# A change to a kernel

A Trainium2 kernel in Tile. Each change is traced through the code before it is run; then its result is given, and at the end why.

## The inputs

The reference program's inputs, by name, type and shape:

~~~text
x: float32 [2, 1024, 256]
ctx_1024: float32 [2, 77, 256]
mask_BxSxS2_ik1: int32 [2, 1024, 77]
L0_attn_Wq: float32 [256, 256]
L0_attn_Wk: float32 [256, 256]
L0_attn_Wv: float32 [256, 256]
L0_attn_rel_table: float32 [511, 16]
L0_attn_gamma: float32 [256]
L0_attn_beta: float32 [256]
L0_xattn_Wq: float32 [16, 256, 16]
L0_xattn_Wk: float32 [16, 256, 16]
L0_xattn_Wv: float32 [16, 256, 16]
L0_xattn_Wu: float32 [256, 256]
L0_xattn_bu: float32 [256]
L0_ffn_W1: float32 [8, 256, 1024]
L0_ffn_b1: float32 [8, 1024]
L0_ffn_W2: float32 [8, 1024, 256]
L0_ffn_b2: float32 [8, 256]
L0_ffn_gate_W: float32 [256, 8]
L0_ffn_shared_W: float32 [256, 256]
L0_ffn_shared_b: float32 [256]
L0_ffn_gamma: float32 [256]
L0_ffn_beta: float32 [256]
~~~

## The kernel

This version passes the check below. Parts that the changes do not touch are left out, as marked.

~~~python
from contextlib import ExitStack
import concourse.bass as bass
import concourse.tile as tile
from concourse import mybir
from concourse.masks import make_identity
from concourse._compat import with_exitstack
F32 = mybir.dt.float32
I32 = mybir.dt.int32
AF = mybir.ActivationFunctionType
ALU = mybir.AluOpType
AX = mybir.AxisListType
P = 128
B = 2
S = 1024
D = 256
H = 16
DH = 16
N = B * S
NT = N // P
QT = S // P
NG = 4
T2 = 77
E = 8
HID = 1024
NH = HID // P
LAG = 10
NP = (2 * N - E * P) // (2 * P)
NS = (2 * N + E * (P - 1)) // P
LEAST = 2 * N // P
NTE = NP + NS - 2 * NP
EB = N // P
FLAT = 510
M_TAB = 1016
@with_exitstack
def decoder_kernel(
# ... lines 36 to 52 left out
    f_b1: bass.AP,
    f_w2: bass.AP,
    f_b2: bass.AP,
    f_gate: bass.AP,
    f_sw: bass.AP,
# ... lines 58 to 61 left out
):
    nc = tc.nc
    const = ctx.enter_context(tc.tile_pool(name="const", bufs=1))
    small = ctx.enter_context(tc.tile_pool(name="small", bufs=4))
    work = ctx.enter_context(tc.tile_pool(name="work", bufs=2))
    psum = ExitStack()
    ctx.enter_context(psum)
    def banks(name, bufs):
        return psum.enter_context(tc.tile_pool(name=name, bufs=bufs, space=bass.MemoryType.PSUM))
    ring = banks("ring", 8)
    def one(name):
        return ring.tile([P, 512], F32, tag="one", name=name)
    by_dve, by_act = nc.vector.tensor_copy, nc.scalar.copy
    moments, tokens = {}, {}
    dram = ctx.enter_context(tc.tile_pool(name="dram", bufs=1, space=bass.MemoryType.DRAM))
    xnd = dram.tile([N, D], F32, name="xnd")
    pairs = dram.tile([2 * N, D], F32, name="pairs")
    xs = const.tile([P, NT, D], F32, name="xs")
    xf = x.rearrange("b s d -> (b s) d")
    outf = out.rearrange("b s d -> (b s) d")
    def load_x(c):
        nc.sync.dma_start(
            out=xs[:, 4 * c : 4 * c + 4, :],
            in_=xf[512 * c : 512 * c + 512, :].rearrange("(t p) d -> p t d", p=P),
        )
    def load_rows(src, name, cols, pool=const, eng=nc.scalar):
        t = pool.tile([P, 2, cols], F32, name=name)
        eng.dma_start(out=t, in_=src.rearrange("(kc p) f -> p kc f", p=P))
        return t
    def load_bcast(src, name, pool=const):
        t = pool.tile([P, D], F32, name=name)
        nc.sync.dma_start(out=t, in_=src.rearrange("(o d) -> o d", o=1).to_broadcast([P, D]))
        return t
    def load_heads(src, name, pool, eng):
        t = pool.tile([P, 2, H, DH], F32, name=name)
        for kc in range(2):
            eng.dma_start(
                out=t[:, kc, :, :], in_=src[:, kc * P : (kc + 1) * P, :].rearrange("h p k -> p h k")
            )
        return t.rearrange("p kc h k -> p kc (h k)")
    ident = const.tile([P, P], F32, name="ident")
    nhalf = const.tile([P, NT], F32, name="nhalf")
    xnT = const.tile([P, 2, N], F32, name="xnT")
    keep = ExitStack()
    kp = keep.enter_context(tc.tile_pool(name="keep", bufs=1))
    bias_o = kp.tile([P, B, QT, D], F32, name="bias_o")
    att = ExitStack()
    at1 = att.enter_context(tc.tile_pool(name="at1", bufs=1))
    at2 = att.enter_context(tc.tile_pool(name="at2", bufs=2))
    first = ExitStack()
    fst = first.enter_context(tc.tile_pool(name="fst", bufs=1))
    def norm_scale(mv, n, eps):
        r = small.tile([P, 4], F32, tag="rstd", name="rstd")
        nc.vector.tensor_scalar(r[:, :n], mv[:, :, 1], eps, None, ALU.add)
        nc.gpsimd.tensor_tensor(r[:, :n], r[:, :n], nhalf[:, :n], ALU.pow)
        return r
    def stats(src, n):
        st = small.tile([P, 4, 6], F32, tag="bnst", name="bnst")
        mv = small.tile([P, 4, 2], F32, tag="bnmv", name="bnmv")
        for t in range(n):
            nc.vector.bn_stats(st[:, t, :], src[:, t, :])
            nc.vector.bn_aggr(mv[:, t, :], st[:, t, :])
        return mv[:, :n, :]
    def measure(c, ts=range(4), src=None):
        if src is None:
            src = xs[:, 4 * c : 4 * c + 4, :]
        if c not in moments:
            moments[c] = (
                small.tile([P, 4, 6], F32, tag="bnst", name=f"bnst{c}"),
                small.tile([P, 4, 2], F32, tag="bnmv", name=f"bnmv{c}"),
            )
        st, mv = moments[c]
        for t in ts:
            nc.vector.bn_stats(st[:, t, :], src[:, t, :])
            nc.vector.bn_aggr(mv[:, t, :], st[:, t, :])
    def deviation(c, eps=1e-5):
        tokens[c] = norm_scale(moments[c][1], 4, eps)
    def offsets(c, live=None, dst=None):
        mv, r = moments.pop(c)[1], tokens[c]
        if live is not None:
            nc.vector.tensor_tensor(r[:, :4], r[:, :4], live, ALU.mult)
        off = small.tile([P, 4], F32, tag="off", name=f"off{c}")
        nc.vector.scalar_tensor_tensor(off, mv[:, :, 0], -1.0, r[:, :4], ALU.mult, ALU.mult)
        if dst is None:
            dst = work.tile([P, 4, D], F32, tag="xn", name="xn")
        tokens[c] = r, off, dst
    def scale(c, ts=range(4), src=None):
        r, off, xn = tokens[c]
        if src is None:
            src = xs[:, 4 * c : 4 * c + 4, :]
        for t in ts:
            nc.scalar.activation(
                xn[:, t, :], src[:, t, :], AF.Identity,
                bias=off[:, t : t + 1], scale=r[:, t : t + 1],
            )
    def turned(c, kc, copy):
        xn = tokens[c][2]
        pt = one("pxT")
        for t in range(4):
            nc.tensor.transpose(
                pt[:, t * P : (t + 1) * P], xn[:, t, kc * P : (kc + 1) * P], ident
            )
        copy(xnT[:, kc, 512 * c : 512 * c + 512], pt)
    def add_rows(c, row):
        src = xs[:, 4 * c : 4 * c + 4, :]
        nc.gpsimd.tensor_tensor(src, src, row.unsqueeze(1).to_broadcast([P, 4, D]), ALU.add)
    def affine_residual(o, dst, c, gamma, eps):
        mv = stats(o, 4)
        r = norm_scale(mv, 4, eps)
        for t in range(4):
            nc.vector.scalar_tensor_tensor(
                o[:, t, :], o[:, t, :], mv[:, t, 0:1], gamma, ALU.subtract, ALU.mult
            )
        for t in range(4):
            nc.vector.scalar_tensor_tensor(
                dst[:, t, :], o[:, t, :], r[:, t : t + 1], xs[:, 4 * c + t, :], ALU.mult, ALU.add
            )
    scrap = const.tile([P, 6048], F32, name="scrap")
    tab = scrap[:, :M_TAB]
    flat_of = at1.tile([P, 1], F32, name="flat_of")
    vaug = at1.tile([P, QT, H, 32, B], F32, name="vaug")
    own, extra, use = (
        [const.tile([P, 1], F32, name=f"{n}{i}") for i in range(2)] for n in ("own", "extra", "use")
    )
    shifts = [at1.tile([P, 4, NG, 32], F32, name=f"shift{i}") for i in range(2)]
    vx = const.tile([P, B, H, 2, DH], F32, name="vx")
    hsel = const.tile([P, 4], F32, name="hsel")
    wqk, raws = {}, {}
    ordered = tc.manual_schedule(
        engines={nc.tensor.engine, nc.vector.engine, nc.scalar.engine, nc.gpsimd.engine}
    )
    ordered.__enter__()
    make_identity(nc, ident)
    nc.gpsimd.memset(nhalf, -0.5)
    load_x(0)
    for name, src in (("wk", a_wk), ("wq", a_wq)):
        raws[name] = load_rows(src, f"{name}raw", D, fst)
    load_x(1)
    wv = load_rows(a_wv, "wv", D, fst, nc.sync)
    load_x(2)
    load_x(3)
    for a in range(8):
        nc.sync.dma_start(out=flat_of[16 * a : 16 * a + 16, :], in_=a_relT[:, FLAT : FLAT + 1])
    cx = fst.tile([P, B, D], F32, name="cx")
    for b in range(B):
        nc.sync.dma_start(out=cx[:T2, b, :], in_=context[b])
    cwk = load_heads(c_wk, "cwk", fst, nc.sync)
    cwv = load_heads(c_wv, "cwv", fst, nc.sync)
    mk = fst.tile([P, NT, T2], I32, name="mk")
    nc.sync.dma_start(out=mk, in_=mask.rearrange("b (t p) k -> p (b t) k", p=P))
    beta_a = load_bcast(a_beta, "beta_a")
    i32 = ident.rearrange("p (g r) -> p g r", r=32)
    for i in range(2):
        nc.vector.tensor_reduce(own[i], i32[:, :, DH * i : DH * i + DH], AX.XY, ALU.add)
        nc.vector.tensor_reduce(extra[i], i32[:, :, DH * (1 - i)], AX.X, ALU.add)
        nc.vector.tensor_tensor(use[i], own[i], extra[i], ALU.add)
    nc.vector.tensor_reduce(
        hsel, ident.rearrange("p (a j r) -> p j a r", a=2, j=4), AX.XY, ALU.add
    )
    nc.scalar.mul(hsel, hsel, 0.25)
# ... lines 222 to 233 left out
    def rest_of_loads():
        nc.vector.tensor_copy(tab[:, FLAT - 7 :], flat_of.to_broadcast([P, M_TAB - FLAT + 7]))
        for a in range(8):
            nc.sync.dma_start(
                out=tab[16 * a : 16 * a + 16, : FLAT + 1 - a], in_=a_relT[:, a : FLAT + 1]
            )
    def clear(kt):
        part = vaug[:, kt : kt + 2]
        for k in range(2):
            nc.gpsimd.memset(part[:, k, :, DH:, :], 0.0)
            nc.gpsimd.memset(part[:, k, :, DH, :], 1.0)
    def clear_rest():
        for m in shifts:
            nc.gpsimd.memset(m, 0.0)
        nc.gpsimd.memset(vx, 0.0)
    gamma_a = load_bcast(a_gamma, "gamma_a")
    bu = load_bcast(c_bu, "bu")
    fgw = const.tile([P, 2, E], F32, name="fgw")
    nc.sync.dma_start(out=fgw, in_=f_gate.rearrange("(kc p) f -> p kc f", p=P))
    cwq = load_heads(c_wq, "cwq", const, nc.sync)
    cwu = const.tile([P, 2, D], F32, name="cwu")
    nc.sync.dma_start(out=cwu, in_=c_wu.rearrange("(kc p) f -> p kc f", p=P))
    def scale_tokens(c):
        mv, r = moments.pop(c)[1], tokens[c]
        xn = work.tile([P, 4, D], F32, tag="xn", name="xn")
# ... lines 259 to 285 left out
    def add_values():
        nc.gpsimd.tensor_tensor(vsum, vaug[:, 0, :, 0:DH, :], vaug[:, 1, :, 0:DH, :], ALU.add)
        for kt in range(2, QT):
            nc.gpsimd.tensor_tensor(vsum, vsum, vaug[:, kt, :, 0:DH, :], ALU.add)
# ... lines 290 to 346 left out
    mb = const.tile([P, NT, T2], F32, name="mb")
    live = const.tile([P, NT], F32, name="live")
    cxT = fst.tile([P, 2, B, T2], F32, name="cxT")
    kbd = const.tile([P, 2, B, 4, T2], F32, name="kbd")
    def context_turn():
        pc = one("pc").rearrange("p (kc f) -> p kc f", kc=2)
        for kc in range(2):
            for b in range(B):
                nc.tensor.transpose(
                    pc[:, kc, b * T2 : (b + 1) * T2],
                    cx[:T2, b, kc * P : (kc + 1) * P],
                    ident[:T2, :T2],
                )
        nc.scalar.copy(cxT.rearrange("p kc b t -> p kc (b t)"), pc[:, :, : B * T2])
    def context_keys(G):
        pk = one("pk")
        for kc in range(2):
# ... lines 364 to 378 left out
        for kc in range(2):
# ... lines 380 to 391 left out
    def mask_bias():
        nc.gpsimd.tensor_scalar(mb, mk, 0, -1000000000.0, ALU.is_equal, ALU.mult)
    def find_live():
        nc.vector.tensor_reduce(live, mb, AX.X, ALU.max)
        nc.vector.tensor_scalar(live, live, 0.0, None, ALU.is_ge)
# ... lines 397 to 399 left out
    def project(w, name, j):
# ... lines 401 to 403 left out
        for kc in range(2):
# ... lines 405 to 416 left out
        for i in range(2):
            if j == 0:
                units[w, "k", i] = at2.tile([P, S], F32, tag=f"kT{i}", name=f"kT{i}_{w}")
# ... lines 420 to 424 left out
    def stream_a(n, hh):
        h, r = n // 8, n % 8
        b, g, qb = halves[h]
        if h not in largest:
            largest[h] = at2.tile([P, 4, 4, 2], F32, tag="mx", name=f"mx{h}", bufs=3)
        qt, kh = r // 2, r % 2
        s = one("sA")
        r0, q0 = 32 * hh, 512 * qb + P * qt
# ... lines 433 to 443 left out
    def find_shift(h):
        i = halves[h][1] % 2
        nc.vector.tensor_reduce(
            shifts[i][:, :, :, DH * (1 - i)], largest.pop(h), AX.X, ALU.max, negate=True
        )
    def shift_queries(h):
# ... lines 450 to 452 left out
        qh = at2.tile([P, 512], F32, tag="qB", name=f"qB{h}")
# ... lines 454 to 468 left out
    def stream_b(m, hh):
        h, kt = m // 8, m % 8
        b, g, qb = halves[h]
        r0 = 32 * hh
# ... lines 473 to 480 left out
        powers[m, hh] = atp.tile([P, 512], F32, tag="pt", name="pt")
        nc.scalar.activation(powers[m, hh], s, AF.Exp, scale=1.0 / 16.0)
    sums = {}
    def times_v(m, copy=by_act):
# ... lines 485 to 495 left out
        if kt == 0:
            sums[h] = atp.tile([P, 512], F32, tag="avs", name=f"avs{h}", bufs=2)
            copy(sums[h], av)
            return
        part = atp.tile([P, 512], F32, tag="part", name=f"part{m}", bufs=3)
        copy(part, av)
        nc.gpsimd.tensor_tensor(sums[h], sums[h], part, ALU.add)
    def collect(h):
        b, g, qb = halves[h]
        if (b, qb) not in outs:
            outs[b, qb] = kp.tile([P, 4, D], F32, tag="o", name=f"o{b}{qb}", bufs=2)
        o, avs = outs[b, qb], sums.pop(h)
        rs = small.tile([P, 4, 4], F32, tag="rs", name="rs")
# ... lines 509 to 527 left out
    acc = scrap[:, : NT * D].rearrange("p (t d) -> p t d", d=D)
    PTs, oTs = {}, {}
    def query(c, G, copy):
        pq = one("pq")
        for kc in range(2):
            nc.tensor.matmul(
                pq,
                lhsT=cwq[:, kc, P * G : P * G + P],
                rhs=xnT[:, kc, 512 * c : 512 * c + 512],
                start=(kc == 0),
                stop=(kc == 1),
            )
        copy(qxs[c % 2][:, G, :], pq)
# ... lines 541 to 556 left out
    def masked(i):
        st = sts[i % 4]
        off = mb[:, i, :].unsqueeze(1).to_broadcast([P, 4, T2])
        for k, s in enumerate(scored.pop(i)):
            nc.vector.tensor_tensor(
                st[:, 4 * k : 4 * k + 4, :], s.rearrange("p (j t) -> p j t", t=T2), off, ALU.add
            )
        maxima[i] = small.tile([P, H], F32, tag="cm", name="cm")
        nc.vector.tensor_reduce(maxima[i], st, AX.X, ALU.max)
    def less(i):
        st, cm = sts[i % 4], maxima.pop(i)
        nc.gpsimd.tensor_tensor(st, st, cm.unsqueeze(2).to_broadcast([P, H, T2]), ALU.subtract)
    def exps(i):
        nc.scalar.activation(sts[i % 4], sts[i % 4], AF.Exp)
    def sums_of(i):
        maxima[i] = small.tile([P, H], F32, tag="cs", name="cs")
        nc.vector.tensor_reduce(maxima[i], sts[i % 4], AX.X, ALU.add)
        nc.vector.reciprocal(maxima[i], maxima[i])
    def shares(i):
        st, cs = sts[i % 4], maxima.pop(i)
        nc.gpsimd.tensor_tensor(st, st, cs.unsqueeze(2).to_broadcast([P, H, T2]), ALU.mult)
    def turn(i):
        c, t = i // 4, i % 4
        if c not in PTs:
            PTs[c] = cr2.tile([P, H, 512], F32, tag="PT", name=f"PT{c}")
        st = sts[i % 4]
        for k in range(4):
            pp = one("ppT").rearrange("p (h f) -> p h f", f=P)
            for h in range(4):
                nc.tensor.transpose(pp[:T2, h, :], st[:, 4 * k + h, :], ident)
            nc.scalar.copy(PTs[c][:T2, 4 * k : 4 * k + 4, P * t : P * t + P], pp[:T2, :, :])
    def attend(c, G):
        b, PT = c // 2, PTs[c]
        if c not in oTs:
            oTs[c] = cr2.tile([P, 2, 512], F32, tag="oT", name=f"oT{c}")
# ... lines 592 to 616 left out
    def alive(c):
        return live[:, 4 * c : 4 * c + 4]
    def norm(c):
        scale(c)
        nc.sync.dma_start(
            out=xnd[512 * c : 512 * c + 512, :].rearrange("(t p) d -> p t d", p=P),
            in_=tokens[c][2],
        )
# ... lines 625 to 640 left out
    def choose(g):
        t0, t1 = groups[g]
        ts = slice(t0, t1)
        shape = [P, t1 - t0, E]
        lg = logits[:, ts, :]
        cand = cr1.tile([P, NT // 2, E], F32, tag="cand", name="cand")[:, : t1 - t0, :]
        for i in range(2):
            top, hot = tops[:, i, ts], hots[:, i, ts, :]
            best = cr1.tile([P, NT // 2], F32, tag="best", name="best")[:, : t1 - t0]
# ... lines 650 to 663 left out
    def earlier_than(g):
        t1 = groups[g][0]
        nc.vector.tensor_reduce(
            earlier, taken[:, :t1, :].rearrange("p t e -> p e t"), AX.X, ALU.add
        )
    def rank_of(g):
        t0, t1 = groups[g]
        n = t1 - t0
        prk = one("prk")[:, : n * E].rearrange("p (t e) -> p t e", e=E)
        parts = [(before, taken[:, t0:t1, :], 0)]
# ... lines 674 to 684 left out
    def place(g):
        t0, t1 = groups[g]
        prk = ranked.pop(g)
        n, ts = t1 - t0, slice(t0, t1)
        at = cr1.tile([P, NT // 2, E], F32, tag="at", name="at")[:, :n, :]
        nc.vector.tensor_tensor(at, prk, lane.unsqueeze(1).to_broadcast([P, n, E]), ALU.add)
        sel = cr1.tile([P, 2, NT // 2, E], F32, tag="sel", name="sel")[:, :, :n, :]
# ... lines 692 to 694 left out
        slot = cr1.tile([P, 2 * n], F32, tag=f"slot{n}", name="slot", bufs=2)
# ... lines 696 to 698 left out
        slot_i = cr1.tile([P, 2 * n], I32, tag=f"slot_i{n}", name="slot_i", bufs=2)
        part_i = cr1.tile([P, 2, 2 * n], I32, tag=f"part_i{n}", name="part_i", bufs=2)
        part = rt.tile([P, 2, 2 * n], F32, name=f"part{t0}")
# ... lines 702 to 706 left out
    def hots_of(c, i):
        part, t = placed[max(c - 1, 0)], 4 if c == 1 else 0
        if c not in hot:
            if c == 3:
                hot[c] = last_col, scrap[:, 4096:5120].rearrange("p (j f) -> p j f", j=8)
            else:
                hot[c] = tuple(cr1.tile([P, 8, P], F32, tag=n, name=n) for n in ("col", "row"))
# ... lines 714 to 727 left out
    def invert(c):
        col, row = hot[c]
        pin = inverted[c] = one("pin")[:, :P]
        for j in range(8):
            nc.tensor.matmul(
                pin, lhsT=col[:, j, :], rhs=row[:, j, :], start=(j == 0), stop=(j == 7)
            )
    def filled(c):
        if c == 0:
            nc.vector.tensor_copy(places, inverted[c])
        else:
            nc.vector.tensor_tensor(places, places, inverted[c], ALU.add)
# ... lines 740 to 795 left out
        def on(job, *args):
            return lambda: job(outs[divmod(c, 2)], *args)
        def half(o, u, other, op):
            o2 = o[:, 2 * u : 2 * u + 2, :]
            nc.gpsimd.tensor_tensor(*other(o2, u), op)
        def times_gamma(o2, u):
            return o2, o2, gamma_a.unsqueeze(1).to_broadcast([P, 2, D])
        def plus_x(o2, u):
            x2 = xs[:, 4 * c + 2 * u : 4 * c + 2 * u + 2, :]
            return x2, x2, o2
# ... lines 806 to 840 left out
    for n in range(steps + 1):
# ... lines 842 to 845 left out
        if n == 9:
            first.close()
            atp = att.enter_context(tc.tile_pool(name="atp", bufs=12))
# ... lines 849 to 864 left out
    def out_of(h):
        b, g, qb = halves[h]
        return 2 * b + qb, outs[b, qb]
    def o_stats(h):
        c, o = out_of(h)
        measure(("o", c), range(4), o)
    def o_dev(h):
        deviation(("o", out_of(h)[0]), 1e-3)
    def o_gamma(h):
        c, o = out_of(h)
        mv = moments.pop(("o", c))[1]
        for t in range(4):
            nc.vector.scalar_tensor_tensor(
                o[:, t, :], o[:, t, :], mv[:, t, 0:1], gamma_a, ALU.subtract, ALU.mult
            )
    def o_add(h):
        c, o = out_of(h)
        r = tokens.pop(("o", c))
        for t in range(4):
            x1 = xs[:, 4 * c + t, :]
            nc.vector.scalar_tensor_tensor(x1, o[:, t, :], r[:, t : t + 1], x1, ALU.mult, ALU.add)
    def exps_b(m):
        for stream, hh in turns:
            if stream == "b":
                stream_b(m, hh)
    by = by_act, by_dve
# ... lines 891 to 950 left out
    rt = ctx.enter_context(tc.tile_pool(name="rt", bufs=1))
    fsw = load_rows(f_sw, "fsw", D, rt, nc.sync)
    fsb = load_bcast(f_sb, "fsb", rt)
    b1 = rt.tile([E, HID], F32, name="b1")
    nc.sync.dma_start(out=b1, in_=f_b1)
    logits = rt.tile([P, NT, E], F32, name="logits")
    hots = rt.tile([P, 2, NT, E], F32, name="hots")
    tops = rt.tile([P, 2, NT], F32, name="tops")
    taken = rt.tile([P, NT, E], F32, name="taken")
    earlier = rt.tile([P, E], F32, name="earlier")
    places = rt.tile([P, P], F32, name="places")
    nta = rt.tile([P, 2, 4 + E], F32, name="nta")
    ntb = rt.tile([P, 2, 4 + E], F32, name="ntb")
    twos = rt.tile([P, 1 + E], F32, name="twos")
    share2 = rt.tile([P, E + 1], F32, name="share2")
    last_col = rt.tile([P, 8, P], F32, name="last_col")
    def number(name, pattern, base, mult, shape):
        i = rt.tile(shape, I32, name=f"{name}_i")
        f = rt.tile(shape, F32, name=name)
        def fill():
            nc.gpsimd.iota(i, pattern=pattern, base=base, channel_multiplier=mult)
            nc.gpsimd.tensor_copy(f, i)
        constants.append(fill)
        return f
    constants = []
    ones = rt.tile([P, P], F32, name="ones")
    before = rt.tile([P, P], F32, name="before")
    euler = rt.tile([P, NT], F32, name="euler")
    def triangle():
        nc.gpsimd.affine_select(
            out=before, in_=ones, compare_op=ALU.is_gt, fill=0.0, base=0,
            pattern=[[1, P]], channel_multiplier=-1,
        )
    def zeros():
        nc.gpsimd.memset(euler, 2.718281828459045)
        for t in (nta, ntb, twos, share2):
            nc.gpsimd.memset(t, 0.0)
    rank = number("rank", [[-1, E]], E, 0, [P, E])
    iota_p = number("iota_p", [[1, P]], 0, 0, [P, P])
    row_no = number("row_no", [[0, 1]], 0, 1, [P, 1])
    lane = number("lane", [[N, E]], 0, 0, [P, E])
    thresh = number("thresh", [[P, EB]], 0, 0, [P, EB])
    slot_no = number("slot_no", [[1, NS]], 0, 0, [P, NS])
    pair_no = number("pair_no", [[N, 2], [P, NT]], 1, 1, [P, 2, NT])
    constants += [lambda: nc.gpsimd.memset(ones, 1.0), triangle, zeros]
    crossing = ExitStack()
    cr2 = crossing.enter_context(tc.tile_pool(name="cr2", bufs=2))
    cr1 = crossing.enter_context(tc.tile_pool(name="cr1", bufs=2))
    sts.append(cr2.tile([P, H, T2], F32, name="st3", bufs=1))
    filled_to = rt.tile([P, E, EB], F32, name="filled_to")
    spare = rt.tile([P, 2, E], F32, name="spare")
    ends = rt.tile([P, E], F32, name="ends")
    past = rt.tile([P, NTE, E], F32, name="past")
    over = rt.tile([P, NTE, E], F32, name="over")
    skipped = rt.tile([P, NTE], F32, name="skipped")
    column = rt.tile([P, NS], F32, name="column")
    pick = rt.tile([P, NS], F32, name="pick")
    owner = rt.tile([P, NTE], F32, name="owner")
    owner_i = rt.tile([P, NTE], I32, name="owner_i")
    count_i = rt.tile([P, 1], I32, name="count_i")
    pair = rt.tile([P, NS], F32, name="pair")
    to_row = rt.tile([P, NS], I32, name="to_row")
    from_row = rt.tile([P, NS], I32, name="from_row")
    mine = rt.tile([E, NTE], F32, name="mine")
    b1s = rt.tile([P, NTE, NH], F32, name="b1s")
    held, weights = {}, {}
    def totals():
        pcn = held["pcn"] = one("pcn")[:, :E]
        for k, rhs in enumerate([earlier] + [taken[:, t, :] for t in range(*groups[2])]):
            nc.tensor.matmul(pcn, lhsT=ones, rhs=rhs, start=(k == 0), stop=(k == 4))
    def owners():
        nc.vector.tensor_tensor(
            filled_to,
            held["pcn"].unsqueeze(2).to_broadcast([P, E, EB]),
            thresh.unsqueeze(1).to_broadcast([P, E, EB]),
            ALU.is_gt,
        )
        nc.vector.tensor_reduce(nta[:, 0, 4:], filled_to, AX.X, ALU.add)
        nc.vector.tensor_reduce(nta[:, 1, 4:], filled_to[:, :, 1::2], AX.X, ALU.add)
        nc.vector.tensor_scalar(spare[:, 1, :], nta[:, 0, 4:], -1.0, float(EB), ALU.mult, ALU.add)
        src, dst = nta, ntb
        for k in (1, 2, 4):
# ... lines 1033 to 1036 left out
        nc.vector.tensor_scalar(
            twos[:, 1:], src[:, 1, 4:], 2.0, float(2 * NP), ALU.mult, ALU.min
        )
        nc.vector.tensor_tensor(ends, src[:, 0, 4:], twos[:, 1:], ALU.subtract)
        nc.vector.tensor_tensor(share2[:, :E], twos[:, 1:], twos[:, :E], ALU.subtract)
        for ts, to, no in (
            (slice(0, NP), twos[:, 1:], slot_no[:, 0 : 2 * NP : 2]),
            (slice(NP, NTE), ends, slot_no[:, : NTE - NP]),
        ):
            shape = [P, ts.stop - ts.start, E]
            nc.vector.tensor_tensor(
                past[:, ts, :],
                to.unsqueeze(1).to_broadcast(shape),
                no.unsqueeze(2).to_broadcast(shape),
                ALU.is_le,
            )
        nc.vector.tensor_reduce(owner, past, AX.X, ALU.add)
        nc.vector.tensor_scalar(owner, owner, float(E - 1), None, ALU.min)
        nc.vector.tensor_copy(owner_i, owner)
        nc.vector.tensor_scalar(
            spare[:, 0, :], share2[:, :E], -1.0, float(EB), ALU.mult, ALU.add
        )
        nc.vector.tensor_tensor(spare[:, 1, :], spare[:, 1, :], share2[:, 1:], ALU.add)
        for k, ts in enumerate((slice(0, NP), slice(NP, NTE))):
            nc.vector.tensor_tensor(
                over[:, ts, :],
                past[:, ts, :],
                spare[:, k, :].unsqueeze(1).to_broadcast([P, ts.stop - ts.start, E]),
                ALU.mult,
            )
        nc.vector.tensor_reduce(skipped, over, AX.X, ALU.add)
        nc.vector.tensor_tensor(
            column[:, : 2 * NP].rearrange("p (i k) -> p i k", k=2),
            slot_no[:, : 2 * NP].rearrange("p (i k) -> p i k", k=2),
            skipped[:, :NP].unsqueeze(2).to_broadcast([P, NP, 2]),
            ALU.add,
        )
# ... lines 1074 to 1076 left out
        )
        nc.vector.tensor_scalar(pick, column, row_no[:, 0:1], None, ALU.is_equal)
        nc.vector.tensor_copy(count_i, ends[:, E - 1 : E])
    def pick_columns():
        held["ppk"] = one("ppk")[:, :NS]
        nc.tensor.matmul(held["ppk"], lhsT=places, rhs=pick, start=True, stop=True)
    def rows():
        ppk = held["ppk"]
        nc.vector.tensor_scalar(pair, ppk, 0.0, float(2 * N + 1), ALU.is_equal, ALU.mult)
        nc.vector.scalar_tensor_tensor(pair, pair, -1.0, ppk, ALU.add, ALU.add)
        nc.vector.tensor_copy(to_row, pair)
        nc.vector.tensor_scalar(from_row, to_row, N - 1, None, ALU.bitwise_and)
    def biases():
        nc.vector.tensor_scalar(mine, owner[:E, :], row_no[:E, 0:1], None, ALU.is_equal)
        pb1 = one("pb1")[:, : NTE * NH].rearrange("p (i h) -> p i h", h=NH)
        for h in range(NH):
            nc.tensor.matmul(
                pb1[:, :, h], lhsT=b1[:, h * P : (h + 1) * P], rhs=mine, start=True, stop=True
            )
        nc.vector.tensor_copy(b1s, pb1)
    work_of.update(
        constant=lambda k: constants[k](),
        turn=turn,
        attend=attend,
        output=output,
        stats=lambda c, u: measure(c, (2 * u, 2 * u + 1)),
        dev=deviation,
        off=offsets,
        norm=norm,
        flip=lambda c, kc, e: turned(c, kc, by[e]),
# ... lines 1107 to 1120 left out
    )
    todo.pop(0)
    while todo[0] != "weights":
        name, *args = todo.pop(0).split(":")
        work_of[name](*map(int, args))
    crossing.close()
    wmoe = ctx.enter_context(tc.tile_pool(name="wmoe", bufs=1))
    w1s = [wmoe.tile([P, 2, HID], F32, name=f"w1_{k}") for k in range(3)]
    w2s = [wmoe.tile([P, NH, D], F32, name=f"w2_{k}") for k in range(3)]
    with tc.tile_pool(name="ff1", bufs=1) as ff1, ExitStack() as later:
        b2s = [ff1.tile([P, D], F32, name=f"b2_{k}") for k in range(3)]
        gamma_f = load_bcast(f_gamma, "gamma_f")
        beta_f = load_bcast(f_beta, "beta_f")
        def fetch_weights(i):
            e = nc.sync.value_load(owner_i[0:1, i : i + 1], min_val=0, max_val=E - 1)
            w1, w2, b2 = w1s[i % 3], w2s[i % 3], b2s[i % 3]
            nc.sync.dma_start(
                out=w1, in_=f_w1[bass.ds(e, 1)].rearrange("o (kc p) f -> p (o kc) f", p=P)
            )
            nc.sync.dma_start(
                out=w2, in_=f_w2[bass.ds(e, 1)].rearrange("o (hc p) f -> p (o hc) f", p=P)
            )
            nc.sync.dma_start(out=b2, in_=f_b2[bass.ds(e, 1)].to_broadcast([P, D]))
            return w1, (w2, b2)
        weights = {i: fetch_weights(i) for i in range(2)}
        for name, *args in (word.split(":") for word in todo[1:]):
            work_of[name](*map(int, args))
        ordered.__exit__(None, None, None)
        psum.close()
        ps2, ps1 = banks("ps2", 3), banks("ps1", 2)
        def big(name):
            return ps2.tile([P, 2, 512], F32, tag="big", name=name)
        def two(name):
            return ps1.tile([P, 512], F32, tag="one", name=name)
        wts = ff1.tile([P, 2, NT], F32, name="wts")
        def weigh():
            w0, w1 = wts[:, 0, :], wts[:, 1, :]
            nc.vector.tensor_tensor(w1, tops[:, 1, :], tops[:, 0, :], ALU.subtract)
            nc.gpsimd.tensor_tensor(w1, euler, w1, ALU.pow)
            nc.vector.tensor_scalar(w0, w1, 1.0, None, ALU.add)
            nc.vector.reciprocal(w0, w0)
            nc.vector.tensor_tensor(w1, w1, w0, ALU.mult)
        def finish_shared(c):
            a4 = acc[:, 4 * c : 4 * c + 4, :]
            nc.gpsimd.tensor_tensor(a4, a4, fsb.unsqueeze(1).to_broadcast([P, 4, D]), ALU.add)
            with tc.issue_after(hidden[c + 1].ins):
                nc.scalar.activation(a4, a4, AF.Gelu)
            nc.vector.tensor_scalar(a4, a4, 0.5, None, ALU.mult)
        ff2 = later.enter_context(tc.tile_pool(name="ff2", bufs=1))
        xgs = [ff2.tile([P, 2, D], F32, name=f"xg_{k}") for k in range(3)]
        xgTs = [ff2.tile([P, 2, 2 * P], F32, name=f"xgT_{k}") for k in range(2)]
        hTs = [ff2.tile([P, NH, 2 * P], F32, name=f"hT_{k}") for k in range(2)]
        ys = [ff2.tile([P, 2, D], F32, name=f"y_{k}") for k in range(2)]
        fetched, hidden = {}, {}
        def blocks(i):
            return [2 * i, 2 * i + 1] if i < NP else [NP + i]
        def fetch(i):
            w1, w2b2 = weights.pop(i) if i in weights else fetch_weights(i)
            xg = xgs[i % 3]
            for s, k in enumerate(blocks(i)):
                fetched[i] = nc.gpsimd.indirect_dma_start(
                    out=xg[:, s, :],
                    out_offset=None,
                    in_=xnd[:, :],
                    in_offset=bass.IndirectOffsetOnAxis(
                        ap=from_row[:, k : k + 1], axis=0
                    ),
                )
            return w1, w2b2, xg
        def first_layer(i, w1, xg):
            n = len(blocks(i))
            cols = n * P
            px = two("px")[:, : 2 * cols].rearrange("p (kc f) -> p kc f", kc=2)
            for kc in range(2):
                for s in range(n):
                    nc.tensor.transpose(
                        px[:, kc, s * P : (s + 1) * P], xg[:, s, kc * P : (kc + 1) * P], ident
                    )
            xgT, hT = xgTs[i % 2][:, :, :cols], hTs[i % 2][:, :, :cols]
            nc.vector.tensor_copy(xgT, px)
            group = 8 // n
            for hc in range(NH):
                if hc % group == 0:
                    ph = big("ph").rearrange("p a (h f) -> p (a h) f", f=cols)
                for kc in range(2):
                    nc.tensor.matmul(
                        ph[:, hc % group, :],
                        lhsT=w1[:, kc, hc * P : (hc + 1) * P],
                        rhs=xgT[:, kc, :],
                        start=(kc == 0),
                        stop=(kc == 1),
                    )
                hidden[i] = nc.scalar.activation(
                    hT[:, hc, :], ph[:, hc % group, :], AF.Gelu, bias=b1s[:, i, hc : hc + 1]
                )
            return hT
        def second_layer(i, w2b2, hT):
            w2, b2 = w2b2
            po = two("po2").rearrange("p (s f) -> p s f", s=2)
            y = ys[i % 2]
            n = len(blocks(i))
            for s in range(n):
                for hc in range(NH):
                    nc.tensor.matmul(
                        po[:, s, :],
                        lhsT=hT[:, hc, s * P : (s + 1) * P],
                        rhs=w2[:, hc, :],
                        start=(hc == 0),
                        stop=(hc == NH - 1),
                    )
            nc.vector.tensor_tensor(
                y[:, :n, :], po[:, :n, :], b2.unsqueeze(1).to_broadcast([P, n, D]), ALU.add
            )
            for s, k in enumerate(blocks(i)):
                nc.gpsimd.indirect_dma_start(
                    out=pairs[:, :],
                    out_offset=bass.IndirectOffsetOnAxis(ap=to_row[:, k : k + 1], axis=0),
                    in_=y[:, s, :],
                    in_offset=None,
                    bounds_check=2 * N - 1,
                    oob_is_err=False,
                )
        def tiles(todo, last, got, behind):
            for i in range(*todo):
                w1, w2, xg = got.pop(i)
                hT = first_layer(i, w1, xg)
                if behind is not None:
                    second_layer(*behind)
                if i + 2 < last:
                    got[i + 2] = fetch(i + 2)
                    if i in asides:
                        with tc.issue_after(fetched[i + 2].ins):
                            asides.pop(i)()
                behind = (i, w2, hT)
            return behind
        always = NP + LEAST - 2 * NP
        got = {0: fetch(0), 1: fetch(1)}
        asides = {9: weigh}
        for c in range(4):
            asides[1 + c] = lambda c=c: finish_shared(c)
            asides[5 + c] = lambda c=c: add_rows(c, beta_f)
        behind = tiles((0, 2), always + 2, got, None)
        behind = tiles((2, always), always + 2, got, behind)
        count = nc.values_load(count_i[0:1, 0:1], min_val=always - NP, max_val=NTE - NP)
        def rest(upto):
            second_layer(*tiles((always, upto), upto, dict(got), behind))
        with ExitStack() as otherwise:
            for upto in range(always + 2, NTE + 1):
                if upto == NTE:
                    rest(upto)
                else:
                    with tc.If(count <= upto - NP) as cmp:
                        rest(upto)
                    otherwise.enter_context(cmp.Else())
        land = [w.rearrange("p a f -> p (a f)") for w in w1s + w2s]
        yts = {}
        for c in range(4):
            for i in range(2):
                yt = land[c][:, 4 * D * i : 4 * D * (i + 1)].rearrange("p (t d) -> p t d", d=D)
                r0 = N * i + 512 * c
                (nc.sync, nc.scalar)[i].dma_start(
                    out=yt, in_=pairs[r0 : r0 + 512, :].rearrange("(t p) d -> p t d", p=P)
                )
                yts[c, i] = yt
        for c in range(4):
            a4 = acc[:, 4 * c : 4 * c + 4, :]
            for t in range(4):
                for i in range(2):
                    nc.vector.scalar_tensor_tensor(
                        a4[:, t, :], yts[c, i][:, t, :], wts[:, i, 4 * c + t : 4 * c + t + 1],
                        a4[:, t, :], ALU.mult, ALU.add,
                    )
            if c == 3:
                affine_residual(a4, a4, c, gamma_f, 1e-5)
            else:
                mv = stats(a4, 4)
                r = norm_scale(mv, 4, 1e-5)
                off = small.tile([P, 4], F32, tag="off", name="off")
                nc.vector.scalar_tensor_tensor(
                    off, mv[:, :, 0], -1.0, r[:, :4], ALU.mult, ALU.mult
                )
                for t in range(4):
                    nc.scalar.activation(
                        a4[:, t, :], a4[:, t, :], AF.Identity,
                        bias=off[:, t : t + 1], scale=r[:, t : t + 1],
                    )
                nc.gpsimd.tensor_tensor(
                    a4, a4, gamma_f.unsqueeze(1).to_broadcast([P, 4, D]), ALU.mult
                )
                nc.gpsimd.tensor_tensor(a4, a4, xs[:, 4 * c : 4 * c + 4, :], ALU.add)
            nc.sync.dma_start(
                out=outf[512 * c : 512 * c + 512, :].rearrange("(t p) d -> p t d", p=P), in_=a4
            )
_INS = [
    "x", "ctx_1024", "mask_BxSxS2_ik1", "L0_attn_Wq", "L0_attn_Wk", "L0_attn_Wv",
    "L0_attn_rel_table", "L0_attn_gamma", "L0_attn_beta", "L0_xattn_Wq", "L0_xattn_Wk",
# ... lines 1317 to 1320 left out
def kernel(**inputs):
# ... lines 1322 to 1325 left out
    from concourse.bass_utils import run_bass_kernel_spmd as _run
    nc = _bacc.Bacc("TRN2", target_bir_lowering=False, num_devices=1)
    arrays, args = {}, []
    for name in _INS:
# ... lines 1330 to 1334 left out
        args.append(
            nc.dram_tensor(
# ... lines 1337 to 1339 left out
    args.append(nc.dram_tensor("out_0_dram", (B, S, D), F32, kind="ExternalOutput").ap())
    with _tile.TileContext(nc) as tc:
        decoder_kernel(tc, *args)
    r = _run(nc, [arrays], core_ids=[0])
    return r.results[0]["out_0_dram"]
~~~

## The check

Each version is built for the chip and then run in the instruction-level simulator with its race detector on. The run must end, and the outputs must be finite and agree with the reference within bounds. A version can fail by a data race, a semaphore race, a deadlock, NaN or inf, wrong values, a read of memory that it has not written, or a refusal by the build. The simulator fills memory that was never written with NaN and refuses most reads of bytes that still belong to an earlier tile. Tile gives a tile its slot at its first write; tiles of one tag take their slots in the order in which the code first writes them, while other ready work may be reordered; a deadlock over slots is found when the kernel is built.

## Change 1, to the kernel above

~~~diff
--- before.py
+++ after.py
@@ -75,6 +75,7 @@
     moments, tokens = {}, {}
     dram = ctx.enter_context(tc.tile_pool(name="dram", bufs=1, space=bass.MemoryType.DRAM))
     xnd = dram.tile([N, D], F32, name="xnd")
+    landed = dram.tile([1, 2, 1], F32, name="landed")
     pairs = dram.tile([2 * N, D], F32, name="pairs")
     xs = const.tile([P, NT, D], F32, name="xs")
     xf = x.rearrange("b s d -> (b s) d")
@@ -176,7 +177,7 @@
             nc.vector.scalar_tensor_tensor(
                 dst[:, t, :], o[:, t, :], r[:, t : t + 1], xs[:, 4 * c + t, :], ALU.mult, ALU.add
             )
-    scrap = const.tile([P, 6048], F32, name="scrap")
+    scrap = const.tile([P, 6144], F32, name="scrap")
     tab = scrap[:, :M_TAB]
     flat_of = at1.tile([P, 1], F32, name="flat_of")
     vaug = at1.tile([P, QT, H, 32, B], F32, name="vaug")
@@ -991,7 +992,7 @@
     lane = number("lane", [[N, E]], 0, 0, [P, E])
     thresh = number("thresh", [[P, EB]], 0, 0, [P, EB])
     slot_no = number("slot_no", [[1, NS]], 0, 0, [P, NS])
-    pair_no = number("pair_no", [[N, 2], [P, NT]], 1, 1, [P, 2, NT])
+    pair_no = number("pair_no", [[N, 2], [P, NT]], 2 * N, 1, [P, 2, NT])
     constants += [lambda: nc.gpsimd.memset(ones, 1.0), triangle, zeros]
     crossing = ExitStack()
     cr2 = crossing.enter_context(tc.tile_pool(name="cr2", bufs=2))
@@ -1008,7 +1009,7 @@
     owner = rt.tile([P, NTE], F32, name="owner")
     owner_i = rt.tile([P, NTE], I32, name="owner_i")
     count_i = rt.tile([P, 1], I32, name="count_i")
-    pair = rt.tile([P, NS], F32, name="pair")
+    pair = rt.tile([P, NS], I32, name="pair")
     to_row = rt.tile([P, NS], I32, name="to_row")
     from_row = rt.tile([P, NS], I32, name="from_row")
     mine = rt.tile([E, NTE], F32, name="mine")
@@ -1081,11 +1082,9 @@
         held["ppk"] = one("ppk")[:, :NS]
         nc.tensor.matmul(held["ppk"], lhsT=places, rhs=pick, start=True, stop=True)
     def rows():
-        ppk = held["ppk"]
-        nc.vector.tensor_scalar(pair, ppk, 0.0, float(2 * N + 1), ALU.is_equal, ALU.mult)
-        nc.vector.scalar_tensor_tensor(pair, pair, -1.0, ppk, ALU.add, ALU.add)
-        nc.vector.tensor_copy(to_row, pair)
-        nc.vector.tensor_scalar(from_row, to_row, N - 1, None, ALU.bitwise_and)
+        nc.vector.tensor_copy(pair, held["ppk"])
+        nc.vector.tensor_scalar(from_row, pair, N - 1, None, ALU.bitwise_and)
+        nc.vector.tensor_scalar(to_row, pair, 2 * N, None, ALU.bitwise_xor)
     def biases():
         nc.vector.tensor_scalar(mine, owner[:E, :], row_no[:E, 0:1], None, ALU.is_equal)
         pb1 = one("pb1")[:, : NTE * NH].rearrange("p (i h) -> p i h", h=NH)
@@ -1127,22 +1126,30 @@
     wmoe = ctx.enter_context(tc.tile_pool(name="wmoe", bufs=1))
     w1s = [wmoe.tile([P, 2, HID], F32, name=f"w1_{k}") for k in range(3)]
     w2s = [wmoe.tile([P, NH, D], F32, name=f"w2_{k}") for k in range(3)]
+    spot = xnT.rearrange("p kc n -> p (kc n)")
+    w1s.append(spot[:, :N].rearrange("p (kc f) -> p kc f", kc=2))
+    w2s.append(spot[:, N:].rearrange("p (hc f) -> p hc f", hc=NH))
     with tc.tile_pool(name="ff1", bufs=1) as ff1, ExitStack() as later:
-        b2s = [ff1.tile([P, D], F32, name=f"b2_{k}") for k in range(3)]
+        b2s = [ff1.tile([P, D], F32, name=f"b2_{k}") for k in range(4)]
         gamma_f = load_bcast(f_gamma, "gamma_f")
         beta_f = load_bcast(f_beta, "beta_f")
-        def fetch_weights(i):
+        def fetch_weights(i, parts=2):
             e = nc.sync.value_load(owner_i[0:1, i : i + 1], min_val=0, max_val=E - 1)
-            w1, w2, b2 = w1s[i % 3], w2s[i % 3], b2s[i % 3]
+            w1, w2, b2 = w1s[i % 4], w2s[i % 4], b2s[i % 4]
             nc.sync.dma_start(
                 out=w1, in_=f_w1[bass.ds(e, 1)].rearrange("o (kc p) f -> p (o kc) f", p=P)
             )
-            nc.sync.dma_start(
-                out=w2, in_=f_w2[bass.ds(e, 1)].rearrange("o (hc p) f -> p (o hc) f", p=P)
-            )
-            nc.sync.dma_start(out=b2, in_=f_b2[bass.ds(e, 1)].to_broadcast([P, D]))
+            def second():
+                nc.sync.dma_start(
+                    out=w2, in_=f_w2[bass.ds(e, 1)].rearrange("o (hc p) f -> p (o hc) f", p=P)
+                )
+                nc.sync.dma_start(out=b2, in_=f_b2[bass.ds(e, 1)].to_broadcast([P, D]))
+            if parts == 1:
+                return w1, (w2, b2), second
+            second()
             return w1, (w2, b2)
-        weights = {i: fetch_weights(i) for i in range(2)}
+        *first_set, second_of_0 = fetch_weights(0, 1)
+        weights = {0: tuple(first_set)}
         for name, *args in (word.split(":") for word in todo[1:]):
             work_of[name](*map(int, args))
         ordered.__exit__(None, None, None)
@@ -1166,6 +1173,20 @@
             with tc.issue_after(hidden[c + 1].ins):
                 nc.scalar.activation(a4, a4, AF.Gelu)
             nc.vector.tensor_scalar(a4, a4, 0.5, None, ALU.mult)
+        diag = [
+            scrap[:, NT * D :].rearrange("p (t f) -> p t f", f=P),
+            ff1.tile([P, NT, P], F32, name="diag"),
+        ]
+        def weight(i, t):
+            return diag[i][:, t, :]
+        made = []
+        def spread(c):
+            made[:] = [None]
+            for t in range(4 * c, 4 * c + 4):
+                for i in range(2):
+                    made[0] = nc.vector.tensor_scalar(
+                        weight(i, t), ident, wts[:, i, t : t + 1], None, ALU.mult
+                    )
         ff2 = later.enter_context(tc.tile_pool(name="ff2", bufs=1))
         xgs = [ff2.tile([P, 2, D], F32, name=f"xg_{k}") for k in range(3)]
         xgTs = [ff2.tile([P, 2, 2 * P], F32, name=f"xgT_{k}") for k in range(2)]
@@ -1175,7 +1196,6 @@
         def blocks(i):
             return [2 * i, 2 * i + 1] if i < NP else [NP + i]
         def fetch(i):
-            w1, w2b2 = weights.pop(i) if i in weights else fetch_weights(i)
             xg = xgs[i % 3]
             for s, k in enumerate(blocks(i)):
                 fetched[i] = nc.gpsimd.indirect_dma_start(
@@ -1186,7 +1206,7 @@
                         ap=from_row[:, k : k + 1], axis=0
                     ),
                 )
-            return w1, w2b2, xg
+            return xg
         def first_layer(i, w1, xg):
             n = len(blocks(i))
             cols = n * P
@@ -1197,7 +1217,11 @@
                         px[:, kc, s * P : (s + 1) * P], xg[:, s, kc * P : (kc + 1) * P], ident
                     )
             xgT, hT = xgTs[i % 2][:, :, :cols], hTs[i % 2][:, :, :cols]
-            nc.vector.tensor_copy(xgT, px)
+            if made:
+                with tc.issue_after(made.pop().ins):
+                    nc.vector.tensor_copy(xgT, px)
+            else:
+                nc.vector.tensor_copy(xgT, px)
             group = 8 // n
             for hc in range(NH):
                 if hc % group == 0:
@@ -1242,10 +1266,12 @@
                 )
         def tiles(todo, last, got, behind):
             for i in range(*todo):
-                w1, w2, xg = got.pop(i)
-                hT = first_layer(i, w1, xg)
+                w1, w2 = weights[i]
+                hT = first_layer(i, w1, got.pop(i))
                 if behind is not None:
                     second_layer(*behind)
+                if i + 3 < last:
+                    weights[i + 3] = fetch_weights(i + 3)
                 if i + 2 < last:
                     got[i + 2] = fetch(i + 2)
                     if i in asides:
@@ -1254,16 +1280,28 @@
                 behind = (i, w2, hT)
             return behind
         always = NP + LEAST - 2 * NP
-        got = {0: fetch(0), 1: fetch(1)}
+        got = {0: fetch(0)}
+        gate_in = nc.sync.dma_start(out=landed, in_=xgs[0][0:1, :, 0:1])
+        got[1] = fetch(1)
+        with tc.issue_after(gate_in.ins):
+            second_of_0()
+            weights[1] = fetch_weights(1)
+            weights[2] = fetch_weights(2)
         asides = {9: weigh}
         for c in range(4):
             asides[1 + c] = lambda c=c: finish_shared(c)
             asides[5 + c] = lambda c=c: add_rows(c, beta_f)
+            asides[10 + c] = lambda c=c: spread(c)
         behind = tiles((0, 2), always + 2, got, None)
         behind = tiles((2, always), always + 2, got, behind)
         count = nc.values_load(count_i[0:1, 0:1], min_val=always - NP, max_val=NTE - NP)
         def rest(upto):
+            kept = dict(weights)
+            if always + 2 < upto:
+                weights[always + 2] = fetch_weights(always + 2)
             second_layer(*tiles((always, upto), upto, dict(got), behind))
+            weights.clear()
+            weights.update(kept)
         with ExitStack() as otherwise:
             for upto in range(always + 2, NTE + 1):
                 if upto == NTE:
@@ -1272,45 +1310,105 @@
                     with tc.If(count <= upto - NP) as cmp:
                         rest(upto)
                     otherwise.enter_context(cmp.Else())
-        land = [w.rearrange("p a f -> p (a f)") for w in w1s + w2s]
-        yts = {}
-        for c in range(4):
-            for i in range(2):
-                yt = land[c][:, 4 * D * i : 4 * D * (i + 1)].rearrange("p (t d) -> p t d", d=D)
-                r0 = N * i + 512 * c
-                (nc.sync, nc.scalar)[i].dma_start(
-                    out=yt, in_=pairs[r0 : r0 + 512, :].rearrange("(t p) d -> p t d", p=P)
-                )
-                yts[c, i] = yt
-        for c in range(4):
-            a4 = acc[:, 4 * c : 4 * c + 4, :]
-            for t in range(4):
+        summed, yts, stats_of, offs = {}, {}, {}, {}
+        engines = {nc.tensor.engine, nc.vector.engine, nc.scalar.engine, nc.gpsimd.engine}
+        with tc.manual_schedule(engines=engines):
+            for c in range(4):
+                halves_of = big("sum") if c < 3 else None
+                for u in range(2):
+                    summed[c, u] = halves_of[:, u, :] if c < 3 else two("sum")
+            for c in range(4):
                 for i in range(2):
-                    nc.vector.scalar_tensor_tensor(
-                        a4[:, t, :], yts[c, i][:, t, :], wts[:, i, 4 * c + t : 4 * c + t + 1],
-                        a4[:, t, :], ALU.mult, ALU.add,
+                    yt = w1s[c][:, i, :].rearrange("p (t d) -> p t d", d=D)
+                    r0 = N * i + 512 * c
+                    (nc.sync, nc.scalar)[i].dma_start(
+                        out=yt, in_=pairs[r0 : r0 + 512, :].rearrange("(t p) d -> p t d", p=P)
                     )
-            if c == 3:
-                affine_residual(a4, a4, c, gamma_f, 1e-5)
-            else:
-                mv = stats(a4, 4)
-                r = norm_scale(mv, 4, 1e-5)
-                off = small.tile([P, 4], F32, tag="off", name="off")
+                    yts[c, i] = yt
+            def rows_of(c, u):
+                return acc[:, 4 * c + 2 * u : 4 * c + 2 * u + 2, :].rearrange("p t d -> p (t d)")
+            def add_up(c):
+                for u in range(2):
+                    for t in range(2):
+                        for i in range(2):
+                            nc.tensor.matmul(
+                                summed[c, u][:, D * t : D * t + D],
+                                lhsT=weight(i, 4 * c + 2 * u + t), rhs=yts[c, i][:, 2 * u + t, :],
+                                start=(c < 2 and i == 0), stop=(i == 1 and (c < 2 or t == 1)),
+                            )
+            def add_shared(c):
+                for u in range(2):
+                    rows_u = rows_of(c, u)
+                    nc.vector.tensor_tensor(rows_u, rows_u, summed[c, u], ALU.add)
+            def source(c, t):
+                if c < 2:
+                    return acc[:, 4 * c + t, :]
+                return summed[c, t // 2][:, D * (t % 2) : D * (t % 2) + D]
+            def measured(c):
+                st = small.tile([P, 4, 6], F32, tag="bnst", name="bnst")
+                mv = small.tile([P, 4, 2], F32, tag="bnmv", name="bnmv")
+                for t in range(4):
+                    nc.vector.bn_stats(st[:, t, :], source(c, t))
+                    nc.vector.bn_aggr(mv[:, t, :], st[:, t, :])
+                stats_of[c] = mv, norm_scale(mv, 4, 1e-5)
+            def shifted_by(c):
+                mv, r = stats_of[c]
+                off = offs[c] = small.tile([P, 4], F32, tag="off", name="off")
                 nc.vector.scalar_tensor_tensor(
                     off, mv[:, :, 0], -1.0, r[:, :4], ALU.mult, ALU.mult
                 )
                 for t in range(4):
                     nc.scalar.activation(
-                        a4[:, t, :], a4[:, t, :], AF.Identity,
+                        acc[:, 4 * c + t, :], source(c, t), AF.Identity,
                         bias=off[:, t : t + 1], scale=r[:, t : t + 1],
                     )
-                nc.gpsimd.tensor_tensor(
-                    a4, a4, gamma_f.unsqueeze(1).to_broadcast([P, 4, D]), ALU.mult
-                )
-                nc.gpsimd.tensor_tensor(a4, a4, xs[:, 4 * c : 4 * c + 4, :], ALU.add)
-            nc.sync.dma_start(
-                out=outf[512 * c : 512 * c + 512, :].rearrange("(t p) d -> p t d", p=P), in_=a4
-            )
+            def put(c, ts=slice(0, 4)):
+                t0, t1 = 4 * c + ts.start, 4 * c + ts.stop
+                nc.sync.dma_start(
+                    out=outf[P * t0 : P * t1, :].rearrange("(t p) d -> p t d", p=P),
+                    in_=acc[:, t0:t1, :],
+                )
+            def times_gamma_f(c, eng):
+                a4 = acc[:, 4 * c : 4 * c + 4, :]
+                eng.tensor_tensor(a4, a4, gamma_f.unsqueeze(1).to_broadcast([P, 4, D]), ALU.mult)
+            def plus_tokens(c):
+                a4 = acc[:, 4 * c : 4 * c + 4, :]
+                nc.vector.tensor_tensor(a4, a4, xs[:, 4 * c : 4 * c + 4, :], ALU.add)
+                put(c)
+            for c in (2, 3):
+                for u in range(2):
+                    nc.tensor.matmul(
+                        summed[c, u], lhsT=ident, rhs=rows_of(c, u), start=True, stop=False
+                    )
+            for c in range(4):
+                add_up(c)
+            add_shared(0)
+            measured(0)
+            add_shared(1)
+            shifted_by(0)
+            measured(1)
+            times_gamma_f(0, nc.gpsimd)
+            measured(2)
+            shifted_by(1)
+            plus_tokens(0)
+            times_gamma_f(1, nc.gpsimd)
+            measured(3)
+            shifted_by(2)
+            mv, r = stats_of[3]
+            for t in range(4):
+                nc.vector.scalar_tensor_tensor(
+                    acc[:, 12 + t, :], source(3, t), mv[:, t, 0:1], gamma_f, ALU.subtract, ALU.mult
+                )
+            plus_tokens(1)
+            times_gamma_f(2, nc.vector)
+            plus_tokens(2)
+            for t in range(4):
+                nc.vector.scalar_tensor_tensor(
+                    acc[:, 12 + t, :], acc[:, 12 + t, :], r[:, t : t + 1], xs[:, 12 + t, :],
+                    ALU.mult, ALU.add,
+                )
+                if t % 2:
+                    put(3, slice(t - 1, t + 1))
 _INS = [
     "x", "ctx_1024", "mask_BxSxS2_ik1", "L0_attn_Wq", "L0_attn_Wk", "L0_attn_Wv",
     "L0_attn_rel_table", "L0_attn_gamma", "L0_attn_beta", "L0_xattn_Wq", "L0_xattn_Wk",
~~~

### Trace

1. The diff, in order.
- `landed`, a [1,2,1] DRAM tile; `scrap` 6048 → 6144 columns.
- `pair_no` base 1 → 2N; `pair` becomes I32; `rows()` uses copy, AND, XOR.
- Fourth weight set `w1s[3]`, `w2s[3]` as views of `xnT`; four `b2s`; `fetch_weights` can be split; only the first matrix of set 0 is prefetched.
- `diag`, `spread`, `made`; `first_layer` has a conditional `issue_after`.
- `fetch` no longer loads weights; `tiles` loads weights i+3; `gate_in`; `rest` saves and restores `weights`.
- New tail: `summed` PSUM tiles, diagonal matmuls, statistics from PSUM for c ≥ 2, a second `manual_schedule`.

2. Constants: NP = 3072/256 = 12, NS = 5112//128 = 39, LEAST = 32, NTE = 12+39-24 = 27, always = 20.

3. Row numbers. A filled slot formerly held p+1, an empty one 0. Now filled is 4096+p, empty still 0.
- `from_row = pair & 2047`: (4096+p)&2047 = p mod 2048; empty gives 0.
- `to_row = pair ^ 4096`: filled gives p; empty gives 4096, above `bounds_check=2 * N - 1` = 4095, so dropped as before.
- The largest value is 8191, thirteen bits, exact in fp32. The copy reads PSUM fp32 and writes I32 in SBUF; AND and XOR run on int32 in SBUF, where bit ops pass raw bits. `hots_of`, which presumably uses `pair_no`, is partly left out; a changed base matters only if it does more than place the number.

4. Space. After `crossing.close()` the new pools take its room. New: w1s+w2s 49152; ff1 4096+2048+128+8192 = 14464; ff2 6144+4096+16384+4096 = 30720; total 94336 bytes. The printed crossing tiles: PT 65536, oT 8192, st3 4928, col/row 16384 = 95040, plus smaller ones such as `cand`, `at`, `sel`. So the new phase does not exceed the old peak. `scrap` adds 384 bytes to every phase; the whole total cannot be formed from the printed lines.

5. Weight slots. `tiles` at i writes slot (i+3)%4 = (i-1)%4. Does set i-1 still have readers?
- Trip i=0: `weights[3]` goes to the `xnT` views, after `ordered.__exit__`; earlier readers of `xnT` were traced before, so the write waits for them. No later printed line reads `xnT` as tokens.
- Trip i=10: slot 1 held set 9. `second_layer(*behind)` for 9 is traced just above the fetch, so its reads precede.
- i=18 loads 21; i=19 loads none (22<22 is false). `got` reaches 21 at i=19.
Slots never overlap a live set.

6. `rest(upto)`. At entry behind is 19 (slot 3), sets 20 and 21 sit in slots 0 and 1. `weights[22]` goes to slot 2, last held by 18, whose second layer was traced at i=19. At i=20 with upto ≥ 24, set 23 goes to slot 3 after `second_layer` of 19. upto=22 loads nothing; upto=23 loads 22 only; upto=27 loads 22 to 26. `weights.clear()` and `update(kept)` restore the same object for the next branch, so every branch starts with sets 20 and 21.

7. The gate. `gate_in` reads `xgs[0][0:1, :, 0:1]`; blocks(0) = [0,1], so both halves were written by `fetch(0)`. Could the edges close a cycle? `fetch(0)` is on gpsimd and needs `from_row` and `xnd`; the edges only hold later sync-queue loads behind `gate_in`. Nothing in `fetch(0)` waits for those loads. `second_of_0()` writes w2 and b2 of set 0 before `second_layer(0)` is traced. `*first_set` is [w1, (w2, b2)], the pair `tiles` unpacks. `landed` is never read, which hurts nothing.

8. `spread`. It runs at i = 10 to 13, `weigh` at 9, so `wts` is written first. `diag[0]` is `scrap[:, 4096:6144]`, 2048 = 16·128 columns; `acc` ends at 4096. The `scrap[:, 4096:5120]` row of `hots_of(3)` is read by `invert`, long before. `made` is popped in `first_layer(i+1)`: a vector-to-vector edge, and `spread` needs nothing from that copy. All 16 tokens × 2 are made by i=13, outside the If blocks.

9. PSUM tail. ps2 has 3 slots of 2 banks, ps1 2 slots of 1 bank. `summed` needs 3 big and 2 one. First writes go c=2, then 3, then 0, 1; three bigs fit in three slots whatever the order, once the FFN tiles are released. No slot deadlock.

10. Accumulation, c<2: each bank has t=0: start, add; then t=1: start, add. The Trainium skill states that a `first_mm` clears bits over the whole bank but not data. Group t=0 is already complete, so its columns keep their sums.
For c≥2: the `ident` matmul with start covers all 512 columns, sets all bits, and t, i additions follow with start=False; other matmuls between go to other banks. No matmul that writes columns 0–255 has `stop=True` itself. Does that break the read? Not on the chip: the PSUM page of the Trainium skill says that `last_mm` has no observable effect on hardware and that hardware allows a synchronised read of a partial sum. The value is 0.5·gelu + Σ w·y, as before.

11. Operands. lhsT is a diagonal [128,128], rhs [128,256] of `w1s[c][:, i, :]`, 1024 columns = 4·256, right for rows N·i+512c. `weight(i, 4c+2u+t)` pairs with `yts[c,i][:, 2u+t]`. Off-diagonal zeros multiply finite rows of `pairs`. `add_shared` and the c=3 `scalar_tensor_tensor` have one PSUM tensor each; gpsimd touches only SBUF (`acc`, `gamma_f`, `r`, `nhalf`).

12. Tail order under `manual_schedule`. V: add 0, stats 0, add 1, off 0 (needs pow 0), stats 1, stats 2, off 1, tokens 0 (needs gpsimd gamma 0, which needs ACT 0), stats 3, off 2, and so on. G: pow0, pow1, gamma0, pow2, gamma1, pow3. Each wait points to something earlier in code order, so no cycle. bnst, bnmv, rstd have four slots for four tiles; off uses three.
ACT overwrites `acc` for c=2 after the `ident` matmul read it; a tracked dependency. VectorE and ScalarE on one bank: ACT reads `summed[2]` after off 2, which follows stats 2 on V; V then reads `summed[3]`, other banks. Does the landing DMA race the FFN? `w1s` and `pairs` accesses are tracked, the If blocks included.

13. Output: `put(0..2)` after tokens; c=3 in halves at t=1 (rows 12–13) and t=3 (14–15). `xs` already has `beta_f` from the asides at 5 to 8. All 16 tiles are stored.

14. Weighing. No fault was followed to a failure. The riskiest new access is the half-bank accumulation for c≥2 onto the `ident` matmul; it closes on `start=True` over the full 512 columns. Remaining doubt is in the unseen `hots_of` and the unformable space total. The forecast is a pass.

Verdict before the run: it passes the check (chance of passing: 80 in 100).

### Result

The version passed the check. It also gave the right result on a Trainium2 chip.

## Why change 1 passed

A near version deadlocked:

~~~text
DeadlockException: Deadlock detected!
Tile diag0_7238 (needed by I-8116, InstTensorScalarPtr from kernel.py::1191) is waiting for a slot of tag 'xn' of pool 'work' (bufs=2); all of that tag's slots are held by diag0_7236, diag0_7237.
If the tiles on a line above must be live at the same time, raise bufs= for their tag or give some of them another tag.
  line 1443, in kernel: with _tile.TileContext(nc) as tc:
~~~

From that version to this one:

~~~diff
--- before.py
+++ after.py
@@ -1176,12 +1176,8 @@
         diag = [
             scrap[:, NT * D :].rearrange("p (t f) -> p t f", f=P),
-            [
-                work.tile([P, 8, P], F32, tag="xn", name=f"diag{k}")[:, t, :]
-                for k in range(2)
-                for t in range(8)
-            ],
+            ff1.tile([P, NT, P], F32, name="diag"),
         ]
         def weight(i, t):
-            return diag[0][:, t, :] if i == 0 else diag[1][t]
+            return diag[i][:, t, :]
         made = []
         def spread(c):
~~~

The easiest place to break is the storage of the second set of diagonals. `spread` writes all 16 slices of `diag[1]` during FFN trips 10 to 13, and nothing reads them until the tail's `add_up` matmuls, so all 16 stay live together. The line that holds is `ff1.tile([P, NT, P], F32, name="diag")`: one 8192-byte tile per partition, in a pool with `bufs=1`, with its own default tag, written and read by slices.

The near version called `work.tile([P, 8, P], F32, tag="xn", ...)` inside a comprehension over `k` and `t`. Each of the 16 evaluations made a new tile and kept only slice `t`. The message says that `diag0_7238`, needed by I-8116, waits for tag 'xn' (bufs=2) while `diag0_7236` and `diag0_7237` hold both slots. These are likely the tiles for t=0, 1 and 2, each first written by the `tensor_scalar` in `spread`.

The first two tiles are released only after the tail matmuls that read them. Those depend on the later FFN trips, which `issue_after` holds behind the writes of `spread`, the waiting one among them, so no slot can come free. The deciding rule comes from the message and the printed lines: one `tile()` call is one tile, and simultaneously live tiles of a tag need that many slots. Two separate [P, 8, P] tiles in that tag were not run.

The trace in hindsight. The forecast was right. One count is false: step 4 puts 2048 bytes for `gamma_f` and `beta_f` into `ff1`, but `load_bcast` is called without a pool and its default is `pool=const`, so `ff1` is 12416 bytes and the three new pools 92288, while those 2048 bytes stand in `const`. The comparison with the crossing tiles still comes out the same way. The pass rested mainly on steps 5, 6, 9, 10 and 12: weight slots, PSUM slots, accumulation flags and tail order. Step 4 counted the 8192 bytes of `diag`, and step 8 showed that all diagonals are made by trip 13. Neither said that `diag[1]` must keep all 16 slices live until the tail, in no more tiles than their tag has slots, which is the point where the near version broke. Step 3 left `hots_of` open, and step 4 left the space total unformed. The simulator pass and the right result on the chip settle both doubts for this run's input; `If` branches that it did not take are not run.

To carry over. When a change keeps values in pool tiles from one phase to a much later one, count how many times the `tile()` call is evaluated, comprehensions included. Compare the tiles live at once under each tag with its `bufs`.
